# A change to a kernel

A Trainium2 kernel in raw Bass. Each change is traced through the code before it is run; then its result is given, and at the end why.

## The inputs

From the reference program:

~~~python
kernel_name = 'mk_perceiver_d1_seqx_r4_b5f116'
~~~

The reference program's inputs, by name, type and shape:

~~~text
x: float32 [2, 256, 256]
ctx_1024: float32 [2, 4096, 256]
mask_1x1xSxS2_bk0: bool [1, 1, 256, 4096]
L0_xattn_wq: float32 [256, 256]
L0_xattn_wk: float32 [256, 256]
L0_xattn_wv: float32 [256, 256]
L0_xattn_wo: float32 [256, 256]
L0_attn_Wq: float32 [256, 256]
L0_attn_bq: float32 [256]
L0_attn_Wk: float32 [256, 256]
L0_attn_bk: float32 [256]
L0_attn_Wv: float32 [256, 256]
L0_attn_bv: float32 [256]
L0_ffn_gate_w: float32 [256, 8]
L0_ffn_gate_up_w: float32 [8, 256, 1024]
L0_ffn_down_w: float32 [8, 512, 256]
~~~

## The kernel

This version passes the check below. Parts that the changes do not touch are left out, as marked.

~~~python
from contextlib import ExitStack
import concourse.bass as bass
from concourse import mybir
F32 = mybir.dt.float32
F32R = mybir.dt.float32r
BF16 = mybir.dt.bfloat16
I32 = mybir.dt.int32
U8 = mybir.dt.uint8
ALU = mybir.AluOpType
ACT = mybir.ActivationFunctionType
AX = mybir.AxisListType.X
P = 128
B, Q, E, S = 2, 256, 256, 4096
H, D = 16, 16
NH = B * H
T = B * Q // P
KIN = E // P
CK = 512
NC = S // CK
KT = S // P
UNITS = 8
UK = S // UNITS
UT = UK // P
STEPS = NH * UNITS
GROUP = 16
NE, F = 8, 512
FT = F // P
PARTS = 3
STACK = 6 * D
ROWS = STACK + PARTS
LEAD_A = 14
# ... lines 32 to 37 stand in the diff
LOADS = 6
def perceiver_block(nc, x, ctx_in, mask_q, mask_k, wq, wk, wv, wo, sq, bq, sk, bk, sv, bv, gate_w, up_w, down_w, out):
    k_parts = nc.dram_tensor("k_parts", (PARTS, NH, D, S), BF16, kind="Internal").ap()
    q_parts = nc.dram_tensor("q_parts", (PARTS, NH, D, Q), BF16, kind="Internal").ap()
    with ExitStack() as ctx:
        def sb(name, shape, dt=F32):
            return ctx.enter_context(nc.sbuf_tensor(name, shape, dt))
        def sem(name):
            return ctx.enter_context(nc.semaphore(name))
        V = sb("V", [P, NH, KT, D])
        qst = sb("qst", [P, SLOTS, Q], BF16)
        xs = sb("xs", [P, T, E])
        xn = sb("xn", [P, T, E])
# ... lines 51 to 56 stand in the diff
        ident = sb("ident", [P, P])
        ident_bf = sb("ident_bf", [P, P], BF16)
        fold = sb("fold", [P, 32])
        stats = sb("stats", [P, T, 6])
        mean_var = sb("mean_var", [P, T, 2])
        var_eps = sb("var_eps", [P, T])
        rstd = sb("rstd", [P, T])
        neg_half = sb("neg_half", [P, T])
        bias_qk = sb("bias_qk", [P, 2, KIN])
        bias_v = sb("bias_v", [1, E])
        ones_row = sb("ones_row", [1, P])
        group_bias = sb("group_bias", [P, P // GROUP, GROUP])
        w_g = sb("w_g", [P, KIN, NE])
# ... lines 70 to 73 left out
        with ExitStack() as phase:
            def of_phase(name, shape, dt=F32):
                return phase.enter_context(nc.sbuf_tensor(name, shape, dt))
            ctx_raw = of_phase("ctx_raw", [P, 2, KIN, CK])
            ctx_high = of_phase("ctx_high", [P, 2, KIN, CK], F32R)
            ctx_low = of_phase("ctx_low", [P, 2, KIN, CK], F32R)
            kp = of_phase("kp", [P, 2, PARTS, CK], BF16)
            rest = of_phase("rest", [P, 2, CK])
            w_high = of_phase("w_high", [P, 2, KIN, E], F32R)
            w_low = of_phase("w_low", [P, 2, KIN, E], F32R)
        with ExitStack() as phase:
# ... lines 85 to 88 left out
            Vh = of_phase("Vh", [P, 2, KT, 32])
            unused = of_phase("unused", [P, 2, UK], BF16)
            kst_early = of_phase("kst_early", [P, 2, S], BF16)
            mask_bias = of_phase("mask_bias", [P, Q // P, S], BF16)
            mask_turned = of_phase("mask_turned", [P, len(PE_UNITS), UT, Q], BF16)
            mask_int = of_phase("mask_int", [P, len(POOL_UNITS), UT, Q], I32)
# ... lines 95 to 100 left out
        with ExitStack() as phase:
            def of_phase(name, shape, dt=F32):
                return phase.enter_context(nc.sbuf_tensor(name, shape, dt))
            xnT_high = of_phase("xnT_high", [P, KIN, B * Q], F32R)
            xnT_low = of_phase("xnT_low", [P, KIN, B * Q], F32R)
            up_high = of_phase("up_high", [P, 2, KIN, 2 * F], F32R)
            up_low = of_phase("up_low", [P, 2, KIN, 2 * F], F32R)
            down_high = of_phase("down_high", [P, 2, FT, E], F32R)
            down_low = of_phase("down_low", [P, 2, FT, E], F32R)
            hid_high = of_phase("hid_high", [P, 2, FT, B * Q], F32R)
            hid_low = of_phase("hid_low", [P, 2, FT, B * Q], F32R)
# ... lines 112 to 120 stand in the diff
        at = half
        q2T = V_flat[:, at:at + 1024].rearrange("p (a t) -> p a t", a=KIN)
        k2T = V_flat[:, at + 1024:at + 2048].rearrange("p (a t) -> p a t", a=KIN)
        v2 = V_flat[:, at + 2048:at + 3072].rearrange("p (t e) -> p t e", t=T)
        attn = V_flat[:, at + 3072:at + 4096].rearrange("p (t e) -> p t e", t=T)
        aT = V_flat[:, at + 4096:at + 5120].rearrange("p (t e) -> p t e", t=T)
        s2 = V_flat[:, at + 5120:at + 5632].rearrange("p (t k) -> p t k", t=T)
        p2 = V_flat[:, at + 5632:at + 6144].rearrange("p (t k) -> p t k", t=T)
        p2T = V_flat[:, at + 6144:at + 6656].rearrange("p (t k) -> p t k", t=T)
        silu = V_flat[:, at + 6656:at + 7680].rearrange("p (s t) -> p s t", s=2)
        hid = V_flat[:, at:at + 1024].rearrange("p (s t) -> p s t", s=2)
        ps_a = ctx.enter_context(nc.psum_tensor("ps_a", [P, 2, 512], F32))
        ps_b = ctx.enter_context(nc.psum_tensor("ps_b", [P, 2, 1024], F32))
        ps_v = ctx.enter_context(nc.psum_tensor("ps_v", [P, 512], F32))
        ps_m = ctx.enter_context(nc.psum_tensor("ps_m", [P, 512], F32))
        BANK = [ps_a[:, 0, :], ps_a[:, 1, :], ps_b[:, 0, 0:512], ps_b[:, 0, 512:1024],
                ps_b[:, 1, 0:512], ps_b[:, 1, 512:1024], ps_v[:, :], ps_m[:, :]]
        max_rows = ps_m[STACK:STACK + PARTS, 0:Q]
        o_cols = ps_m[:, Q:Q + 64].rearrange("p (t d) -> p t d", t=2)
        x_in, wq_in, wk_in, wv_in, wo_in, small_in = (sem(n) for n in ("x_in", "wq_in", "wk_in", "wv_in", "wo_in", "small_in"))
        mask_q_in, mask_k_in, self_in, out_done = (sem(n) for n in ("mask_q_in", "mask_k_in", "self_in", "out_done"))
        ctx_in_s = [sem(f"ctx_in{j}") for j in range(2)]
        k_out = [[sem(f"k_out{b}{e}") for e in range(2)] for b in range(B)]
        q_out = sem("q_out")
# ... lines 145 to 156 stand in the diff
        a_ps, tiles_seen, a_max, chain, neg_ready, rows_ps, rows_ready = (sem(n) for n in ("a_ps", "tiles_seen", "a_max", "chain", "neg_ready", "rows_ps", "rows_ready"))
        b_ps, exp_done, pool_masked, pv_done, vh_ready = (sem(n) for n in ("b_ps", "exp_done", "pool_masked", "pv_done", "vh_ready"))
        oT_ready, o_ps, o_stored = sem("oT_ready"), sem("o_ps"), sem("o_stored")
        attn_ready, aT_ps, aT_ready, wo_ps = (sem(n) for n in ("attn_ready", "aT_ps", "aT_ready", "wo_ps"))
        qk2_ps, qk2_ready, v2_ps, v2_ready = (sem(n) for n in ("qk2_ps", "qk2_ready", "v2_ps", "v2_ready"))
        s2_ps, s2_ready, p2_ready, p2T_ps, p2T_ready, o2_ps = (sem(n) for n in ("s2_ps", "s2_ready", "p2_ready", "p2T_ps", "p2T_ready", "o2_ps"))
        gate_ps, gate_sub, gate_exp = sem("gate_ps"), sem("gate_sub"), sem("gate_exp")
        xnT_high_ready, xnT_split = sem("xnT_high_ready"), sem("xnT_split")
        up_high_ready, up_split, down_high_ready, down_split = (sem(n) for n in ("up_high_ready", "up_split", "down_high_ready", "down_split"))
# ... lines 166 to 171 stand in the diff
            for b in range(B):
                for e in range(2):
                    sp.sem_inc(k_out[b][e], 1)
            sp.dma_start(w_raw[:, 0], wk).then_inc(wk_in, 16)
            sp.dma_start(ctx_raw[:, 0], ctx_in[0]).then_inc(ctx_in_s[0], 16)
            sp.dma_start(w_raw[:, 1], wv).then_inc(wv_in, 16)
            sp.dma_start(ctx_raw[:, 1], ctx_in[1]).then_inc(ctx_in_s[1], 16)
            sp.dma_start(xs[:], x.rearrange("(t p) e -> p t e", p=P)).then_inc(x_in, 16)
            sp.dma_start(raw_k, mask_k.rearrange("(t p) q -> p t q", p=P)).then_inc(mask_k_in, 16)
            sp.dma_start(raw_q, mask_q.rearrange("(t p) k -> p t k", p=P)).then_inc(mask_q_in, 16)
            sp.dma_start(w_q[:], wq).then_inc(wq_in, 16)
            sp.dma_start(w_o[:], wo).then_inc(wo_in, 16)
            sp.dma_start(bias_qk[:, 0, :], bq).then_inc(small_in, 16)
# ... lines 185 to 198 stand in the diff
                sp.dma_start(kst[slot][80:96, :], k_parts[0, n]).then_inc(stack_in[slot], 16)
# ... lines 200 to 225 stand in the diff
            for n in range(2, SLOTS):
                load_stacks(n, n)
            with sp.Fori(0, NH // SLOTS - 1) as i:
                for slot in range(SLOTS):
                    n = sp.snap(i * SLOTS + (SLOTS + slot))
                    sp.wait_ge(b_ps, i * (SLOTS * UNITS) + (slot + 1) * UNITS)
                    load_stacks(n, slot)
# ... lines 233 to 236 left out
            sp.wait_ge(vh_ready, H)
# ... lines 238 to 253 left out
        def _(pool):
            for e in range(2):
                pool.sem_inc(kl_ready[e], 1)
            pool.memset(neg_half[:], -0.5).then_inc(pool_consts, 1)
            pool.memset(ident[:], 0.0).then_inc(pool_consts, 1)
            pool.memset(fold[:], 0.0).then_inc(pool_consts, 1)
            pool.memset(group_bias[:], 0.0).then_inc(pool_consts, 1)
            pool.wait_ge(pool_consts, 4)
            pool.affine_select(out=ident[:], in_=ident[:], compare_op=ALU.not_equal, fill=1.0, base=0,
                               pattern=[[-1, P]], channel_multiplier=1).then_inc(consts, 1)
# ... lines 264 to 274 stand in the diff
                                   pattern=[[-1, 32]], channel_multiplier=1).then_inc(pool_consts, 1)
                pool.wait_ge(pool_consts, 5 + g)
            pool.affine_select(out=group_bias[:], in_=group_bias[:], compare_op=ALU.is_ge, fill=-BIG, base=0,
                               pattern=[[-GROUP, P // GROUP], [0, GROUP]], channel_multiplier=1).then_inc(pool_consts, 1)
            pool.wait_ge(pool_consts, 9)
            pool.affine_select(out=group_bias[:], in_=group_bias[:], compare_op=ALU.is_ge, fill=-BIG, base=GROUP - 1,
                               pattern=[[GROUP, P // GROUP], [0, GROUP]], channel_multiplier=-1).then_inc(consts, 1)
# ... lines 282 to 300 stand in the diff
                        pool.wait_ge(exp_done, n * UNITS + (u + 1))
                        tile = probs[:, u % 4, :]
                        keep = mask_int[:, POOL_UNITS.index(u)].rearrange("p k q -> p (k q)")
                        pool.tensor_tensor(tile.bitcast(I32), tile.bitcast(I32), keep, ALU.mult).then_inc(pool_masked, 1)
            rstds(1)
            def low_weights(base, e):
                s = e % 2
                pool.wait_ge(up_high_ready, base + (e + 1))
                pool.tensor_tensor(up_low[:, s], up_sb[:, s], up_high[:, s].bitcast(F32), ALU.subtract).then_inc(up_split, 1)
                pool.wait_ge(down_high_ready, base + (e + 1))
                pool.tensor_tensor(down_low[:, s], down_sb[:, s], down_high[:, s].bitcast(F32),
                                   ALU.subtract).then_inc(down_split, 1)
            low_weights(0, 0)
            rstds(2)
            low_weights(0, 1)
            with pool.Fori(0, NE // 2 - 1) as i:
                for j in range(2):
                    low_weights(i * 2, j + 2)
        @block.scalar
# ... lines 320 to 365 stand in the diff
                act.wait_ge(b_ps, base + g + 1)
                if g >= 4:
                    act.wait_ge(pv_done, base + (g - 3))
                act.activation(probs[:, g % 4, :], ps_b[:, g % 2, :], ACT.Exp).then_inc(exp_done, 1)
            def copy_rows(base, n):
                act.wait_ge(rows_ps, base + n + 1)
                act.activation(qst[STACK:ROWS, n % SLOTS, :], max_rows, ACT.Copy).then_inc(rows_ready, 1)
            def copy_oT(base, n):
                act.wait_ge(pv_done, base * UNITS + UNITS * (n + 1))
                if n >= 2:
                    act.wait_ge(o_ps, base + (n - 1))
# ... lines 377 to 387 stand in the diff
                if s % UNITS == 4 and s // UNITS + 1 < NH:
                    copy_rows(heads, s // UNITS + 1)
                if s + LEAD_B < STEPS:
                    exp_unit(base, s + LEAD_B)
                if s % UNITS == 6 and s // UNITS + 1 < NH:
                    n = s // UNITS + 1
                    if n >= 2:
                        act.wait_ge(pv_done, base + UNITS * (n - 1))
                    copy_vh(heads + n, n % 2)
            for s in range(FIRST):
                step(0, 0, s)
            body = SLOTS * UNITS
# ... lines 400 to 405 left out
            def high_up(base, e):
# ... lines 407 to 410 left out
                act.activation(up_high[:, s], up_sb[:, s], ACT.Copy).then_inc(up_high_ready, 1)
            def high_down(base, e):
# ... lines 413 to 416 left out
                act.activation(down_high[:, s], down_sb[:, s], ACT.Copy).then_inc(down_high_ready, 1)
            for t in range(T):
                act.wait_ge(aT_ps, t + 1)
                act.activation(aT[:, t, :], BANK[t][:, 0:E], ACT.Copy).then_inc(aT_ready, 1)
# ... lines 421 to 433 left out
            for t in range(T):
                act.wait_ge(p2T_ps, t + 1)
                act.activation(p2T[:, t, :], BANK[t][:, 256:384], ACT.Copy).then_inc(p2T_ready, 1)
# ... lines 437 to 441 left out
            for t in range(T):
                act.wait_ge(xnT_ready, 2 * T + t + 1)
            act.activation(xnT_high[:], xnT[:], ACT.Copy).then_inc(xnT_high_ready, 1)
            def gates(base, e):
                for f in range(FT):
                    act.wait_ge(up_ps, base * FT + (FT * e + f + 1))
                    act.activation(silu[:, f % 2, :], BANK[2 * (f % 2)], ACT.Silu).then_inc(silu_ready, 1)
                    act.wait_ge(hid_ready, base * FT + (FT * e + f + 1))
                    act.activation(hid_high[:, e % 2, f, :], hid[:, f % 2, :], ACT.Copy).then_inc(hid_high_ready, 1)
# ... lines 451 to 458 left out
        def _(dve):
            count = [0]
            def link(ins):
                count[0] += 1
                ins.then_inc(dve_own, 1)
                dve.wait_ge(dve_own, count[0])
            def mark(ins):
                count[0] += 1
                ins.then_inc(dve_own, 1)
            def layer_norm(n):
                for t in range(T):
                    mark(dve.bn_stats(stats[:, t, :], xs[:, t, :]))
                dve.wait_ge(dve_own, count[0])
                for t in range(T):
                    mark(dve.bn_aggr(mean_var[:, t, :], stats[:, t, :]))
                dve.wait_ge(dve_own, count[0])
                dve.tensor_scalar(var_eps[:], mean_var[:, :, 1], EPS, None, ALU.add).then_inc(var_ready, 1)
                dve.wait_ge(rstd_ready, n + 1)
                for t in range(T):
# ... lines 478 to 545 stand in the diff
                    dve.wait_ge(a_ps, base * 2 + (2 * a + t + 1))
                    dve.sem_inc(tiles_seen, 1)
                    dve.tensor_tensor_reduce(unused[:, t, :], ps_a[:, t, :], mask_bias[:, t, u * UK:(u + 1) * UK],
                                             1.0, -BIG, ALU.add, ALU.max,
                                             unit_max[:, n % 2, t, u:u + 1]).then_inc(a_max, 1)
            def negate_max(heads, n):
# ... lines 552 to 556 left out
                dve.tensor_scalar(neg_parts[:, p, :, 0], head_max[:, p, :], -1.0, None, ALU.mult).then_inc(chain, 1)
                dve.wait_ge(chain, heads * 4 + (4 * n + 2))
                dve.scalar_tensor_tensor(neg_rest[:, p, :], head_max[:, p, :], -1.0, neg_parts[:, p, :, 0],
                                         ALU.mult, ALU.subtract).then_inc(chain, 1)
# ... lines 561 to 563 left out
                dve.tensor_tensor(neg_parts[:, p, :, 2], neg_rest[:, p, :], neg_parts[:, p, :, 1],
                                  ALU.subtract).then_inc(neg_ready, 1)
            def store_o(heads, n):
                dve.wait_ge(o_ps, heads + n + 1)
                dve.tensor_copy(O[:, heads + n, :, :], o_cols[:, :, 0:D + 1]).then_inc(o_stored, 1)
# ... lines 569 to 646 left out
            def hidden(base, e):
                for f in range(FT):
                    dve.wait_ge(silu_ready, base * FT + (FT * e + f + 1))
                    dve.tensor_tensor(hid[:, f % 2, :], silu[:, f % 2, :], BANK[2 * (f % 2) + 1],
                                      ALU.mult).then_inc(hid_ready, 1)
                    dve.wait_ge(hid_high_ready, base * FT + (FT * e + f + 1))
                    dve.tensor_tensor(hid_low[:, e % 2, f, :], hid[:, f % 2, :], hid_high[:, e % 2, f, :].bitcast(F32),
                                      ALU.subtract).then_inc(hid_split, 1)
            def add_expert(base, e):
                for t in range(T):
                    dve.wait_ge(down_ps, base * T + (T * e + t + 1))
                    dve.scalar_tensor_tensor(xs[:, t, :], BANK[4 + t][:, 0:E], wgt[:, base + e, t:t + 1],
                                             xs[:, t, :], ALU.mult, ALU.add).then_inc(summed, 1)
            dve.wait_ge(xnT_high_ready, 1)
            dve.tensor_tensor(xnT_low[:], xnT[:], xnT_high[:].bitcast(F32), ALU.subtract).then_inc(xnT_split, 1)
# ... lines 662 to 670 left out
        def _(pe):
            def transpose_xn(n, first_bank):
                for t in range(T):
                    pe.wait_ge(xn_ready, T * n + t + 1)
                    for a in range(KIN):
                        ins = pe.transpose(BANK[first_bank + t][:, a * P:(a + 1) * P], xn[:, t, a * P:(a + 1) * P],
                                           ident[:])
                    ins.then_inc(xnT_ps, 1)
            def product(out, high, low, to_high, to_low, start, stop):
# ... lines 680 to 721 stand in the diff
                if u == 0:
                    pe.wait_ge(stack_in[slot], base * (16 * LOADS // (SLOTS * UNITS)) + 16 * LOADS * (n // SLOTS + 1))
                for t in range(2):
                    if a >= 1:
                        pe.wait_ge(a_max, base * 2 + (2 * a + t - 1))
                    pe.matmul(ps_a[:, t, :], qst[0:STACK, slot, t * P:(t + 1) * P],
                              kst[slot][0:STACK, u * UK:(u + 1) * UK], start=True, stop=True).then_inc(a_ps, 1)
            def turn_max(heads, n):
# ... lines 730 to 732 left out
                for t in range(2):
                    ins = pe.matmul(ps_m[STACK:STACK + PARTS, t * P:(t + 1) * P], neg_parts[:, n % 2, t, 0:PARTS],
                                    ident_bf[:], start=True, stop=True)
                ins.then_inc(rows_ps, 1)
            def scores(base, heads, g):
                n, u = g // UNITS, g % UNITS
                slot = n % SLOTS
                if u == 0:
                    pe.wait_ge(rows_ready, heads + n + 1)
                    if slot >= 2:
                        pe.wait_ge(ones_set, 2)
# ... lines 744 to 750 left out
                for k in range(UT):
                    key = u * UK + k * P
                    ins = pe.matmul(ps_b[:, g % 2, k * Q:(k + 1) * Q], kst[slot][0:ROWS, key:key + P],
                                    qst[0:ROWS, slot, :], start=u not in PE_UNITS, stop=True,
                                    skip_group_check=u in PE_UNITS)
                ins.then_inc(b_ps, 1)
            def values(base, heads, g):
                n, u = g // UNITS, g % UNITS
                if u in POOL_UNITS:
                    masked = n * len(POOL_UNITS) + POOL_UNITS.index(u) + 1
                    pe.wait_ge(pool_masked, heads * len(POOL_UNITS) + masked)
# ... lines 762 to 767 left out
                for k in range(UT):
                    ins = pe.matmul(ps_v[32 * k:32 * k + 32, 0:Q], Vh[:, n % 2, u * UT + k, :],
                                    probs[:, g % 4, k * Q:(k + 1) * Q], start=(u == 0), stop=(u == UNITS - 1))
                ins.then_inc(pv_done, 1)
            def fold_o(heads, n):
                pe.wait_ge(oT_ready, heads + n + 1)
                for t in range(2):
# ... lines 775 to 784 stand in the diff
                scores_for_max(0, a)
            turn_max(0, 0)
            for a in range(UNITS, LEAD_A):
                scores_for_max(0, a)
            for g in range(LEAD_B):
                scores(0, 0, g)
            def step(base, heads, s):
                n = s // UNITS
                if s + LEAD_A < STEPS:
                    scores_for_max(base, s + LEAD_A)
                if s % UNITS == 2 and s >= UNITS:
# ... lines 796 to 812 left out
            for t in range(T):
                pe.wait_ge(attn_ready, t + 1)
                for a in range(KIN):
                    ins = pe.transpose(BANK[t][:, a * P:(a + 1) * P], attn[:, t, a * P:(a + 1) * P], ident[:])
                ins.then_inc(aT_ps, 1)
            for t in range(T):
                pe.wait_ge(aT_ready, t + 1)
                for a in range(KIN):
                    ins = pe.matmul(BANK[4 + t][:, 0:E], aT[:, t, a * P:(a + 1) * P], w_o[:, a, :],
                                    start=(a == 0), stop=(a == KIN - 1))
                ins.then_inc(wo_ps, 1)
            transpose_xn(1, 0)
            pe.wait_ge(self_in, 48)
            pe.wait_ge(xnT_ready, 2 * T)
            for m, w in enumerate((self_w[:, 0], self_w[:, 1])):
                for e in range(KIN):
                    for a in range(KIN):
                        ins = pe.matmul(BANK[4 + 2 * m + e], w[:, a, e * P:(e + 1) * P], xnT[:, a, :],
# ... lines 831 to 838 left out
            for t in range(T):
                for e in range(KIN):
                    ins = pe.matmul(BANK[4 + t][:, 0:P], q2T[:, e, t * P:(t + 1) * P], k2T[:, e, t * P:(t + 1) * P],
# ... lines 842 to 852 left out
            for t in range(T):
                for a in range(KIN):
                    ins = pe.matmul(ps_m[:, t * NE:(t + 1) * NE], xnT[:, a, t * P:(t + 1) * P], w_g[:, a, :],
                                    start=(a == 0), stop=(a == KIN - 1))
            ins.then_inc(gate_ps, 1)
            def up(base, e):
                pe.wait_ge(up_split, base + (e + 1))
                for f in range(FT):
                    if e or f >= 2:
                        pe.wait_ge(hid_ready, base * FT + (FT * e + f - 1))
                    for m in range(2):
                        for a in range(KIN):
                            col = m * F + f * P
                            ins = product(BANK[2 * (f % 2) + m], up_high[:, e % 2, a, col:col + P],
                                          up_low[:, e % 2, a, col:col + P], xnT_high[:, a, :], xnT_low[:, a, :],
                                          a == 0, a == KIN - 1)
                    ins.then_inc(up_ps, 1)
            def down(base, e):
# ... lines 871 to 873 left out
                for t in range(T):
                    for f in range(FT):
                        cols = slice(t * P, (t + 1) * P)
                        ins = product(BANK[4 + t][:, 0:E], hid_high[:, e % 2, f, cols], hid_low[:, e % 2, f, cols],
                                      down_high[:, e % 2, f, :], down_low[:, e % 2, f, :], f == 0, f == FT - 1)
                    ins.then_inc(down_ps, 1)
# ... lines 880 to 889 left out
def kernel(x, ctx_1024, mask_1x1xSxS2_bk0, L0_xattn_wq, L0_xattn_wk, L0_xattn_wv, L0_xattn_wo, L0_attn_Wq,
           L0_attn_bq, L0_attn_Wk, L0_attn_bk, L0_attn_Wv, L0_attn_bv, L0_ffn_gate_w, L0_ffn_gate_up_w,
           L0_ffn_down_w):
    import numpy as np
    import concourse.bacc as bacc
    from concourse.bass_utils import run_bass_kernel_spmd
# ... lines 896 to 905 stand in the diff
        "gate_w": L0_ffn_gate_w, "up_w": ups, "down_w": L0_ffn_down_w,
    }
    arrays = {name: np.ascontiguousarray(a) for name, a in arrays.items()}
    nc = bacc.Bacc("TRN2", target_bir_lowering=False, num_devices=1)
    args = {name: nc.dram_tensor(name, a.shape, mybir.dt.from_np(a.dtype), kind="ExternalInput").ap()
            for name, a in arrays.items()}
    out = nc.dram_tensor("out", (B * Q, E), F32, kind="ExternalOutput").ap()
    perceiver_block(nc, out=out, **args)
    got = run_bass_kernel_spmd(nc, [arrays], core_ids=[0])
    return got.results[0]["out"].reshape(B, Q, E)
~~~

## The check

Each version is built for the chip and then run in the instruction-level simulator with its race detector on. The run must end, and the outputs must be finite and agree with the reference within bounds. A version can fail by a data race, a semaphore race, a deadlock, NaN or inf, wrong values, a read of memory that it has not written, or a refusal by the build. The simulator fills memory that was never written with NaN and refuses most reads of bytes that still belong to an earlier tile.

## Change 1, to the kernel above

~~~diff
--- before.py
+++ after.py
@@ -32,6 +32,7 @@
 LEAD_B = 3
 PE_UNITS = (1, 4, 6)
 POOL_UNITS = tuple(u for u in range(UNITS) if u not in PE_UNITS)
+MASK_SLICE = len(POOL_UNITS) * UT * Q // NC
 BIG = 3.0e38
 EPS = 1e-5
 SLOTS = 4
@@ -51,6 +52,7 @@
         xnT = sb("xnT", [P, KIN, B * Q])
         w_q = sb("w_q", [P, KIN, E])
         w_o = sb("w_o", [P, KIN, E])
+        qp = sb("qp", [P, PARTS, KIN, B * Q], BF16)
         O = sb("O", [P, NH, Q // P, D + 1])
         norm = sb("norm", [P, NH, Q // P])
         any_kept = sb("any_kept", [P, NH, Q // P])
@@ -112,9 +114,10 @@
         V_flat = V[:].rearrange("p h k d -> p (h k d)")
         half = H * KT * D
         w_raw = V_flat[:, half:half + 2 * KIN * E].rearrange("p (w a n) -> p w a n", w=2, a=KIN)
-        qp = V_flat[:, half + 1024:half + 2560].bitcast(BF16).rearrange("p (a e t) -> p a e t", a=PARTS, e=KIN)
         raw_q = V_flat[:, half + 2560:half + 4608].bitcast(U8).rearrange("p (t k) -> p t k", t=Q // P)
         raw_k = V_flat[:, half + 4608:half + 6656].bitcast(U8).rearrange("p (k q) -> p k q", k=KT)
+        raw_k_flat = V_flat[:, half + 4608:half + 6656].bitcast(U8)
+        mask_int_flat = mask_int[:].rearrange("p u k q -> p (u k q)")
         up_sb = V_flat[:, 0:2 * KIN * 2 * F].rearrange("p (s a n) -> p s a n", s=2, a=KIN)
         down_sb = V_flat[:, 4096:4096 + 2 * FT * E].rearrange("p (s a n) -> p s a n", s=2, a=FT)
         self_w = V_flat[:, 6144:6144 + 3 * KIN * E].rearrange("p (w a n) -> p w a n", w=3, a=KIN)
@@ -145,12 +148,12 @@
         stack_in = [sem(f"stack_in{j}") for j in range(SLOTS)]
         up_in = [sem(f"up_in{j}") for j in range(2)]
         down_in = [sem(f"down_in{j}") for j in range(2)]
-        pool_consts, dve_consts, consts, ones_set, dve_own = (sem(n) for n in ("pool_consts", "dve_consts", "consts", "ones_set", "dve_own"))
+        pool_consts, vh_set, consts, ones_set, dve_own = (sem(n) for n in ("pool_consts", "vh_set", "consts", "ones_set", "dve_own"))
         var_ready, rstd_ready, xn_ready, xnT_ps, xnT_ready = (sem(n) for n in ("var_ready", "rstd_ready", "xn_ready", "xnT_ps", "xnT_ready"))
         masks_ready = sem("masks_ready")
         k_ps, kh_ready, km_ready, v_ps = (sem(n) for n in ("k_ps", "kh_ready", "km_ready", "v_ps"))
         w_high_ready, w_split, ctx_high_ready, ctx_split = (sem(n) for n in ("w_high_ready", "w_split", "ctx_high_ready", "ctx_split"))
-        k_rest = [sem(f"k_rest{j}") for j in range(2)]
+        k_rest = sem("k_rest")
         kl_ready = [sem(f"kl_ready{e}") for e in range(2)]
         v_stored = [sem(f"v_stored{j}") for j in range(2)]
         q_ps, q_high, q_split = sem("q_ps"), sem("q_high"), sem("q_split")
@@ -166,6 +169,19 @@
         up_ps, silu_ready, hid_ready, hid_high_ready, hid_split, down_ps, summed = (sem(n) for n in (
             "up_ps", "silu_ready", "hid_ready", "hid_high_ready", "hid_split", "down_ps", "summed"))
         block = ctx.enter_context(nc.Block())
+        def all_chunks(eng, chunk, after_first, after_q):
+            with eng.Fori(0, NC // 2) as i:
+                for c in range(2):
+                    chunk(c, i)
+            after_first()
+            for c in range(NC, NC + 2):
+                chunk(c, 0)
+            after_q()
+            with eng.Fori(0, NC // 2 - 2) as i:
+                for c in range(NC + 2, NC + 4):
+                    chunk(c, i)
+            for c in range(2 * NC - 2, 2 * NC):
+                chunk(c, 0)
         FIRST, LAST = UNITS, STEPS - 3 * UNITS
         @block.sync
         def _(sp):
@@ -185,14 +201,15 @@
             sp.dma_start(bias_qk[:, 1, :], bk).then_inc(small_in, 16)
             sp.dma_start(bias_v[:], bv.rearrange("(o e) -> o e", o=1)).then_inc(small_in, 16)
             sp.dma_start(w_g[:], gate_w.rearrange("(a p) n -> p a n", p=P)).then_inc(small_in, 16)
-            def store_k(b, i, j):
+            def serve_chunk(c, i):
+                b, j = c // NC, c % 2
+                if c < 2 * NC - 2:
+                    sp.wait_ge(ctx_split, i * 2 + (c + 1))
+                    sp.dma_start(ctx_raw[:, j], ctx_in[i * 2 + (c + 2)]).then_inc(ctx_in_s[j], 16)
                 for e in range(2):
-                    sp.wait_ge(kl_ready[e], i * 2 + (NC * b + j + 2))
+                    sp.wait_ge(kl_ready[e], i * 2 + (c + 2))
                     rows = k_parts[:, b * H + e * 8:b * H + e * 8 + 8].rearrange("a h d k -> (h d) a k")
-                    sp.dma_start(rows[:, :, bass.ds((i * 2 + j) * CK, CK)], kp[:, e]).then_inc(k_out[b][e], 16)
-            def load_chunk(b, i, j):
-                sp.wait_ge(ctx_split, i * 2 + (NC * b + j + 1))
-                sp.dma_start(ctx_raw[:, j], ctx_in[i * 2 + (NC * b + j + 2)]).then_inc(ctx_in_s[j], 16)
+                    sp.dma_start(rows[:, :, bass.ds(i * (2 * CK) + (c % NC) * CK, CK)], kp[:, e]).then_inc(k_out[b][e], 16)
             def load_stacks(n, slot):
                 sp.dma_start(kst[slot][0:48, :], k_parts[0:3, n]).then_inc(stack_in[slot], 16)
                 sp.dma_start(kst[slot][48:80, :], k_parts[0:2, n]).then_inc(stack_in[slot], 16)
@@ -200,26 +217,18 @@
                 sp.dma_start(qst[0:48, slot, :], q_parts[0:1, n].broadcast_to([3, D, Q])).then_inc(stack_in[slot], 16)
                 sp.dma_start(qst[48:80, slot, :], q_parts[1:2, n].broadcast_to([2, D, Q])).then_inc(stack_in[slot], 16)
                 sp.dma_start(qst[80:96, slot, :], q_parts[2, n]).then_inc(stack_in[slot], 16)
-            with sp.Fori(0, NC // 2) as i:
-                for j in range(2):
-                    load_chunk(0, i, j)
-                    store_k(0, i, j)
-            for e in range(KIN):
-                sp.wait_ge(q_split, e + 1)
-                for a in range(PARTS):
-                    to = q_parts[a].rearrange("(b h) d q -> (h d) b q", b=B)[e * P:(e + 1) * P]
-                    sp.dma_start(to, qp[:, a, e, :].rearrange("p (b q) -> p b q", b=B)).then_inc(q_out, 16)
-            sp.wait_ge(q_out, 16 * PARTS * KIN)
-            for e in range(2):
-                sp.wait_ge(k_out[0][e], 16 * NC + 1)
-            for n in range(2):
-                load_stacks(n, n)
-            with sp.Fori(0, NC // 2 - 1) as i:
-                for j in range(2):
-                    load_chunk(1, i, j)
-                    store_k(1, i, j)
-            for j in range(2):
-                store_k(1, NC // 2 - 1, j)
+            def serve_q():
+                for e in range(KIN):
+                    sp.wait_ge(q_split, e + 1)
+                    for a in range(PARTS):
+                        to = q_parts[a].rearrange("(b h) d q -> (h d) b q", b=B)[e * P:(e + 1) * P]
+                        sp.dma_start(to, qp[:, a, e, :].rearrange("p (b q) -> p b q", b=B)).then_inc(q_out, 16)
+                sp.wait_ge(q_out, 16 * PARTS * KIN)
+                for e in range(2):
+                    sp.wait_ge(k_out[0][e], 16 * NC + 1)
+                for n in range(2):
+                    load_stacks(n, n)
+            all_chunks(sp, serve_chunk, lambda: None, serve_q)
             sp.wait_ge(v_ps, 2 * B * NC)
             for e in range(2):
                 sp.wait_ge(k_out[1][e], 16 * NC + 1)
@@ -264,11 +273,6 @@
             def rstds(n):
                 pool.wait_ge(var_ready, n + 1)
                 pool.tensor_tensor(rstd[:], var_eps[:], neg_half[:], ALU.pow).then_inc(rstd_ready, 1)
-            pool.wait_ge(mask_k_in, 16)
-            for u in POOL_UNITS:
-                ins = pool.tensor_scalar(mask_int[:, POOL_UNITS.index(u)], raw_k[:, u * UT:(u + 1) * UT, :], 1.0, None,
-                                         ALU.mult)
-            ins.then_inc(masks_ready, 1)
             rstds(0)
             for g in range(4):
                 pool.affine_select(out=fold[:], in_=fold[:], compare_op=ALU.not_equal, fill=1.0, base=-32 * g,
@@ -282,19 +286,21 @@
             pool.wait_ge(consts, 3)
             pool.memset(kst_early[STACK:ROWS, :, :], 1.0).then_inc(ones_set, 1)
             pool.wait_ge(ones_set, 1)
-            for b in range(B):
-                with pool.Fori(0, NC // 2) as i:
-                    for j in range(2):
-                        for e in range(2):
-                            pool.wait_ge(km_ready, i * 4 + (2 * NC * b + 2 * j + e + 1))
-                            pool.tensor_tensor(kp[:, e, 2, :], rest[:, e, :], kp[:, e, 1, :],
-                                               ALU.subtract).then_inc(kl_ready[e], 1)
+            with pool.Fori(0, B * NC) as c:
+                for e in range(2):
+                    pool.wait_ge(km_ready, c * 2 + (e + 1))
+                    pool.tensor_tensor(kp[:, e, 2, :], rest[:, e, :], kp[:, e, 1, :], ALU.subtract).then_inc(kl_ready[e], 1)
             pool.wait_ge(v_ps, 2 * B * NC)
             for e in range(2):
+                pool.wait_ge(kl_ready[e], B * NC + 1)
                 pool.wait_ge(k_out[1][e], 16 * NC + 1)
+            pool.memset(Vh[:], 0.0).then_inc(vh_set, 1)
+            pool.wait_ge(vh_set, 1)
+            pool.memset(Vh[:, :, :, D:D + 1], 1.0).then_inc(vh_set, 1)
+            pool.wait_ge(vh_set, 2)
             pool.memset(kst_late[STACK:ROWS, :, :], 1.0).then_inc(ones_set, 1)
             pool.wait_ge(ones_set, 2)
-            pool.wait_ge(masks_ready, 2 + NC)
+            pool.wait_ge(masks_ready, 2 * NC + 1)
             with pool.Fori(0, NH) as n:
                 for u in range(UNITS):
                     if u in POOL_UNITS:
@@ -320,46 +326,50 @@
         def _(act):
             act.wait_ge(consts, 1)
             act.activation(ident_bf[:], ident[:], ACT.Copy).then_inc(consts, 1)
-            def high_chunk(c, i, j):
+            def high_chunk(c, i):
+                j = c % 2
                 act.wait_ge(ctx_in_s[j], i * 16 + 16 * (c // 2 + 1))
                 act.activation(ctx_high[:, j], ctx_raw[:, j], ACT.Copy).then_inc(ctx_high_ready, 1)
-            def split_k(b, i, j, split_next):
+            def split_k(c, i):
+                b, j = c // NC, c % 2
                 for e in range(2):
-                    act.wait_ge(k_ps, i * 4 + (2 * NC * b + 2 * j + e + 1))
-                    act.wait_ge(k_out[b][e], i * 32 + (16 * j + 1))
-                    act.activation(kp[:, e, 0, :], BANK[2 * j + e], ACT.Copy).then_inc(kh_ready, 1)
+                    act.wait_ge(k_ps, i * 4 + (2 * c + e + 1))
+                    act.wait_ge(k_out[b][e], i * 32 + (16 * (c % NC) + 1))
+                    act.activation(kp[:, e, 0, :], BANK[e], ACT.Copy).then_inc(kh_ready, 1)
                 for e in range(2):
-                    act.wait_ge(k_rest[j], i * 2 + (NC * b + e + 2))
+                    act.wait_ge(k_rest, i * 4 + (2 * c + e + 2))
                     act.activation(kp[:, e, 1, :], rest[:, e, :], ACT.Copy).then_inc(km_ready, 1)
-                if split_next:
-                    act.wait_ge(v_ps, i * 4 + 2 * (NC * b + j + 1))
-                    high_chunk(NC * b + j + 2, i, j)
+                if b == 0:
+                    part = bass.ds(i * (2 * MASK_SLICE) + c * MASK_SLICE, MASK_SLICE)
+                    act.activation(mask_int_flat[:, part], raw_k_flat[:, bass.ds(
+                        i * (2 * MASK_SLICE) + (c * MASK_SLICE + len(PE_UNITS) * UT * Q), MASK_SLICE)],
+                        ACT.Copy).then_inc(masks_ready, 1)
+                if c < 2 * NC - 2:
+                    act.wait_ge(v_ps, i * 4 + 2 * (c + 1))
+                    high_chunk(c + 2, i)
             for w, arrived in enumerate((wk_in, wv_in)):
                 act.wait_ge(arrived, 16)
                 act.activation(w_high[:, w], w_raw[:, w], ACT.Copy).then_inc(w_high_ready, 1)
-                high_chunk(w, 0, w)
-            with act.Fori(0, NC // 2) as i:
-                for j in range(2):
-                    split_k(0, i, j, True)
+                high_chunk(w, 0)
+            act.wait_ge(mask_k_in, 16)
+            def turn_x():
+                for k in range(T // 2):
+                    act.wait_ge(xnT_ps, 2 * (k + 1))
+                    act.activation(xnT[:, :, k * 2 * P:(k + 1) * 2 * P].rearrange("p a (t q) -> p t a q", t=2),
+                                   BANK[6 + k].rearrange("p (t a q) -> p t a q", t=2, a=KIN), ACT.Copy).then_inc(xnT_ready, 2)
+            def high_q():
+                for e in range(KIN):
+                    act.wait_ge(q_ps, e + 1)
+                    act.activation(qp[:, 0, e, :], BANK[6 + e], ACT.Copy, scale=float(D) ** -0.5).then_inc(q_high, 1)
+                for e in range(2):
+                    act.wait_ge(k_out[0][e], 16 * NC + 1)
+            all_chunks(act, split_k, turn_x, high_q)
             def copy_xnT(n, first_bank):
                 for t in range(T):
                     act.wait_ge(xnT_ps, T * n + t + 1)
                     act.activation(xnT[:, :, t * P:(t + 1) * P],
                                    BANK[first_bank + t][:, 0:E].rearrange("p (a q) -> p a q", a=KIN),
                                    ACT.Copy).then_inc(xnT_ready, 1)
-            copy_xnT(0, 0)
-            for e in range(KIN):
-                act.wait_ge(q_ps, e + 1)
-                if e == 0:
-                    act.wait_ge(k_out[0][0], 16 * NC + 1)
-                act.activation(qp[:, 0, e, :], BANK[4 + e], ACT.Copy, scale=float(D) ** -0.5).then_inc(q_high, 1)
-            for e in range(2):
-                act.wait_ge(k_out[0][e], 16 * NC + 1)
-            with act.Fori(0, NC // 2 - 1) as i:
-                for j in range(2):
-                    split_k(1, i, j, True)
-            for j in range(2):
-                split_k(1, NC // 2 - 1, j, False)
             def copy_vh(n, p):
                 act.activation(Vh[:, p, :, 0:D], V[:, n], ACT.Copy).then_inc(vh_ready, 1)
             def exp_unit(base, g):
@@ -377,11 +387,14 @@
                 act.activation(oT[:, n % 2, :], ps_v[:, 0:Q], ACT.Copy).then_inc(oT_ready, 1)
             for b in range(2):
                 act.wait_ge(v_stored[b], 2 * NC + 1)
-            act.wait_ge(dve_consts, 2)
-            copy_vh(0, 0)
+            for e in range(2):
+                act.wait_ge(kl_ready[e], B * NC + 1)
+                act.wait_ge(k_out[1][e], 16 * NC + 1)
             copy_rows(0, 0)
             for g in range(LEAD_B):
                 exp_unit(0, g)
+            act.wait_ge(vh_set, 2)
+            copy_vh(0, 0)
             def step(base, heads, s):
                 if s % UNITS == 0 and s > 0:
                     copy_oT(heads, s // UNITS - 1)
@@ -478,68 +491,56 @@
                     dve.tensor_scalar(xn[:, t, :], xs[:, t, :], mean_var[:, t, 0:1], rstd[:, t:t + 1],
                                       ALU.subtract, ALU.mult).then_inc(xn_ready, 1)
             for j in range(2):
-                dve.sem_inc(k_rest[j], 1)
                 dve.sem_inc(v_stored[j], 1)
+            dve.sem_inc(k_rest, 1)
             dve.sem_inc(summed, 1)
-            def low_chunk(c, i, j):
+            def low_chunk(c, i):
                 dve.wait_ge(ctx_high_ready, i * 2 + (c + 1))
-                dve.tensor_tensor(ctx_low[:, j], ctx_raw[:, j], ctx_high[:, j].bitcast(F32),
+                dve.tensor_tensor(ctx_low[:, c % 2], ctx_raw[:, c % 2], ctx_high[:, c % 2].bitcast(F32),
                                   ALU.subtract).then_inc(ctx_split, 1)
-            def store_kv(b, i, j, split_next):
+            def store_kv(c, i):
+                b, j = c // NC, c % 2
                 for e in range(2):
-                    dve.wait_ge(kh_ready, i * 4 + (2 * NC * b + 2 * j + e + 1))
-                    dve.wait_ge(kl_ready[e], i * 2 + (NC * b + j + 1))
-                    dve.tensor_tensor(rest[:, e, :], BANK[2 * j + e], kp[:, e, 0, :],
-                                      ALU.subtract).then_inc(k_rest[j], 1)
+                    dve.wait_ge(kh_ready, i * 4 + (2 * c + e + 1))
+                    dve.wait_ge(kl_ready[e], i * 2 + (c + 1))
+                    dve.tensor_tensor(rest[:, e, :], BANK[e], kp[:, e, 0, :],
+                                      ALU.subtract).then_inc(k_rest, 1)
                 for v in range(2):
-                    dve.wait_ge(v_ps, i * 4 + (2 * NC * b + 2 * j + v + 1))
-                    to = V[:, b * H:(b + 1) * H, bass.ds(i * 8 + (4 * j + 2 * v), 2), :]
-                    dve.tensor_copy(to, BANK[4 + 2 * j + v].rearrange("p (k h d) -> p h k d", k=2, h=H)
+                    dve.wait_ge(v_ps, i * 4 + (2 * c + v + 1))
+                    to = V[:, b * H:(b + 1) * H, bass.ds(i * 8 + (4 * (c % NC) + 2 * v), 2), :]
+                    dve.tensor_copy(to, BANK[2 + 2 * j + v].rearrange("p (k h d) -> p h k d", k=2, h=H)
                                     ).then_inc(v_stored[j], 1)
-                if split_next:
-                    low_chunk(NC * b + j + 2, i, j)
+                if c < 2 * NC - 2:
+                    low_chunk(c + 2, i)
+                if b == 0:
+                    keys = bass.ds(i * (2 * CK) + c * CK, CK)
+                    dve.tensor_scalar(mask_bias[:, :, keys], raw_q[:, :, keys], BIG, -BIG, ALU.mult,
+                                      ALU.add).then_inc(masks_ready, 1)
             for w in range(2):
                 dve.wait_ge(w_high_ready, w + 1)
                 dve.tensor_tensor(w_low[:, w], w_raw[:, w], w_high[:, w].bitcast(F32), ALU.subtract).then_inc(w_split, 1)
-                low_chunk(w, 0, w)
+                low_chunk(w, 0)
             dve.wait_ge(x_in, 16)
             layer_norm(0)
             dve.wait_ge(mask_k_in, 16)
             for u in PE_UNITS:
-                ins = dve.tensor_scalar(mask_turned[:, PE_UNITS.index(u)], raw_k[:, u * UT:(u + 1) * UT, :], BIG, -BIG,
+                ins = dve.tensor_scalar(mask_turned[:, PE_UNITS.index(u)], raw_k[:, PE_UNITS.index(u) * UT:(PE_UNITS.index(u) + 1) * UT, :], BIG, -BIG,
                                         ALU.mult, ALU.add)
             ins.then_inc(masks_ready, 1)
             dve.wait_ge(mask_q_in, 16)
-            with dve.Fori(0, NC // 2) as i:
-                for j in range(2):
-                    store_kv(0, i, j, True)
-                    keys = bass.ds((i * 2 + j) * CK, CK)
-                    dve.tensor_scalar(mask_bias[:, :, keys], raw_q[:, :, keys], BIG, -BIG, ALU.mult,
-                                      ALU.add).then_inc(masks_ready, 1)
-            for e in range(KIN):
-                dve.wait_ge(q_high, e + 1)
-                dve.wait_ge(kl_ready[e], NC + 1)
-                rest_q = rest[:, e, :]
-                link(dve.scalar_tensor_tensor(rest_q, BANK[4 + e], float(D) ** -0.5, qp[:, 0, e, :],
-                                              ALU.mult, ALU.subtract))
-                link(dve.tensor_copy(qp[:, 1, e, :], rest_q))
-                dve.tensor_tensor(qp[:, 2, e, :], rest_q, qp[:, 1, e, :], ALU.subtract).then_inc(q_split, 1)
+            def split_q():
+                for e in range(KIN):
+                    dve.wait_ge(q_high, e + 1)
+                    rest_q = xn[:, 2 * e:2 * e + 2, :].rearrange("p t e -> p (t e)")
+                    link(dve.scalar_tensor_tensor(rest_q, BANK[6 + e], float(D) ** -0.5, qp[:, 0, e, :],
+                                                  ALU.mult, ALU.subtract))
+                    link(dve.tensor_copy(qp[:, 1, e, :], rest_q))
+                    dve.tensor_tensor(qp[:, 2, e, :], rest_q, qp[:, 1, e, :], ALU.subtract).then_inc(q_split, 1)
+            all_chunks(dve, store_kv, lambda: dve.wait_ge(masks_ready, 2 * NC + 1), split_q)
             for n in range(NE):
                 ins = dve.memset(rank[:, n:n + 1], float(NE - n))
             mark(ins)
             mark(dve.memset(ones_row[:], 1.0))
-            dve.wait_ge(q_out, 16 * PARTS * KIN)
-            with dve.Fori(0, NC // 2 - 1) as i:
-                for j in range(2):
-                    store_kv(1, i, j, True)
-            for j in range(2):
-                store_kv(1, NC // 2 - 1, j, False)
-            for e in range(2):
-                dve.wait_ge(kl_ready[e], B * NC + 1)
-                dve.wait_ge(k_out[1][e], 16 * NC + 1)
-            dve.memset(Vh[:], 0.0).then_inc(dve_consts, 1)
-            dve.wait_ge(dve_consts, 1)
-            dve.memset(Vh[:, :, :, D:D + 1], 1.0).then_inc(dve_consts, 1)
             def maxima(base, a):
                 u, n = a % UNITS, a // UNITS
                 for t in range(2):
@@ -680,42 +681,43 @@
                 pe.matmul(out, high, to_high, start=start, stop=False)
                 pe.matmul(out, high, to_low, start=False, stop=False)
                 return pe.matmul(out, low, to_high, start=False, stop=stop)
-            def project_kv(b):
-                with pe.Fori(0, NC // 2) as i:
-                    for j in range(2):
-                        pe.wait_ge(ctx_split, i * 2 + (NC * b + j + 1))
-                        pe.wait_ge(k_rest[j], i * 2 + (NC * b + 1))
-                        for e in range(2):
-                            for a in range(KIN):
-                                cols = slice(e * P, (e + 1) * P)
-                                ins = product(BANK[2 * j + e], w_high[:, 0, a, cols], w_low[:, 0, a, cols],
-                                              ctx_high[:, j, a, :], ctx_low[:, j, a, :], a == 0, a == KIN - 1)
-                            ins.then_inc(k_ps, 1)
-                        pe.wait_ge(v_stored[j], i * 2 + (NC * b + 1))
-                        for v in range(2):
-                            for k in range(2):
-                                for a in range(KIN):
-                                    keys = slice((2 * v + k) * P, (2 * v + k + 1) * P)
-                                    ins = product(BANK[4 + 2 * j + v][:, k * E:(k + 1) * E],
-                                                  ctx_high[:, j, a, keys], ctx_low[:, j, a, keys],
-                                                  w_high[:, 1, a, :], w_low[:, 1, a, :], a == 0, a == KIN - 1)
-                            ins.then_inc(v_ps, 1)
+            def project_kv(c, i):
+                j = c % 2
+                pe.wait_ge(ctx_split, i * 2 + (c + 1))
+                pe.wait_ge(k_rest, i * 4 + (2 * c + 1))
+                for e in range(2):
+                    for a in range(KIN):
+                        cols = slice(e * P, (e + 1) * P)
+                        ins = product(BANK[e], w_high[:, 0, a, cols], w_low[:, 0, a, cols],
+                                      ctx_high[:, j, a, :], ctx_low[:, j, a, :], a == 0, a == KIN - 1)
+                    ins.then_inc(k_ps, 1)
+                pe.wait_ge(v_stored[j], i * 2 + (2 * (c // 2) + 1))
+                for v in range(2):
+                    for k in range(2):
+                        for a in range(KIN):
+                            keys = slice((2 * v + k) * P, (2 * v + k + 1) * P)
+                            ins = product(BANK[2 + 2 * j + v][:, k * E:(k + 1) * E],
+                                          ctx_high[:, j, a, keys], ctx_low[:, j, a, keys],
+                                          w_high[:, 1, a, :], w_low[:, 1, a, :], a == 0, a == KIN - 1)
+                    ins.then_inc(v_ps, 1)
+            def turn_x():
+                for t in range(T):
+                    pe.wait_ge(xn_ready, t + 1)
+                    for a in range(KIN):
+                        at = ((t % 2) * KIN + a) * P
+                        ins = pe.transpose(BANK[6 + t // 2][:, at:at + P], xn[:, t, a * P:(a + 1) * P], ident[:])
+                    ins.then_inc(xnT_ps, 1)
+            def project_q():
+                pe.wait_ge(wq_in, 16)
+                pe.wait_ge(xnT_ready, T)
+                for e in range(KIN):
+                    for a in range(KIN):
+                        ins = pe.matmul(BANK[6 + e], w_q[:, a, e * P:(e + 1) * P], xnT[:, a, :],
+                                        start=(a == 0), stop=(a == KIN - 1))
+                    ins.then_inc(q_ps, 1)
             pe.wait_ge(w_split, 2)
             pe.wait_ge(consts, 1)
-            project_kv(0)
-            for j in range(2):
-                pe.wait_ge(k_rest[j], NC + 1)
-                pe.wait_ge(v_stored[j], NC + 1)
-            transpose_xn(0, 0)
-            pe.wait_ge(wq_in, 16)
-            pe.wait_ge(xnT_ready, T)
-            for e in range(KIN):
-                for a in range(KIN):
-                    ins = pe.matmul(BANK[4 + e], w_q[:, a, e * P:(e + 1) * P], xnT[:, a, :],
-                                    start=(a == 0), stop=(a == KIN - 1))
-                ins.then_inc(q_ps, 1)
-            pe.wait_ge(q_split, KIN)
-            project_kv(1)
+            all_chunks(pe, project_kv, turn_x, project_q)
             def scores_for_max(base, a):
                 n, u = a // UNITS, a % UNITS
                 slot = n % SLOTS
@@ -775,10 +777,10 @@
                     ins = pe.matmul(o_cols[:, t, 0:D + 1], oT[:, n % 2, t * P:(t + 1) * P], fold[:, 0:D + 1],
                                     start=True, stop=True)
                 ins.then_inc(o_ps, 1)
+            pe.wait_ge(k_rest, 2 * B * NC + 1)
             for j in range(2):
-                pe.wait_ge(k_rest[j], B * NC + 1)
                 pe.wait_ge(v_stored[j], B * NC + 1)
-            pe.wait_ge(masks_ready, 2 + NC)
+            pe.wait_ge(masks_ready, 2 * NC + 1)
             pe.wait_ge(consts, 3)
             pe.wait_ge(ones_set, 1)
             for a in range(UNITS):
@@ -896,10 +898,12 @@
     def turned(w):
         return np.asarray(w).T.reshape(KIN, P, E).transpose(1, 0, 2)
     mask = np.asarray(mask_1x1xSxS2_bk0).reshape(Q, S)
+    units = mask.T.reshape(UNITS, UK, Q)
+    turned_mask = np.concatenate([units[u] for u in PE_UNITS + POOL_UNITS])
     chunks = np.asarray(ctx_1024).reshape(B * NC, CK, KIN, P).transpose(0, 3, 2, 1)
     ups = np.asarray(L0_ffn_gate_up_w).reshape(NE, KIN, P, 2 * F).transpose(0, 2, 1, 3)
     arrays = {
-        "x": np.asarray(x).reshape(B * Q, E), "ctx_in": chunks, "mask_q": mask, "mask_k": mask.T,
+        "x": np.asarray(x).reshape(B * Q, E), "ctx_in": chunks, "mask_q": mask, "mask_k": turned_mask,
         "wq": turned(L0_xattn_wq), "wk": turned(L0_xattn_wk), "wv": turned(L0_xattn_wv), "wo": turned(L0_xattn_wo),
         "sq": turned(L0_attn_Wq), "bq": np.asarray(L0_attn_bq).reshape(KIN, P).T, "sk": turned(L0_attn_Wk), "bk": np.asarray(L0_attn_bk).reshape(KIN, P).T,
         "sv": turned(L0_attn_Wv), "bv": L0_attn_bv,
~~~

### Trace

1. Hunks in order.
 - `MASK_SLICE` is added.
 - `qp` becomes its own tensor, [P, 3, 2, 512] BF16.
 - Flat views of `raw_k` and `mask_int` appear.
 - `dve_consts` becomes `vh_set`, and `k_rest` becomes one semaphore.
 - `all_chunks` orders the 16 chunks on SP, ACT, DVE and PE.
 - SP gets `serve_chunk` and `serve_q`.
 - Pool loses the int mask and gains the `Vh` memsets.
 - ACT gets `split_k(c, i)`, the mask slices, `turn_x` and `high_q`.
 - ACT also gets new waits before `copy_rows`.
 - DVE gets `store_kv(c, i)` and `split_q`, with `rest_q` in `xn`.
 - PE puts K in banks 0-1, V in banks 2-5, and x and q in banks 6-7.
 - The host reorders `mask_k`.

2. Space. `qp` adds 3*2*512*2 = 6144 bytes per partition. Phase two prints 8192+2048+16384+16384+6144+20480 bytes besides the tensors left out (lines 85-88 and 95-100), so the total cannot be formed. No printed line shows an overflow.

3. Does `all_chunks` cover each chunk once? NC = 8. The first loop has i = 0..3 and c = 0,1, giving 0..7. Then `after_first`, chunks 8 and 9, `after_q`, i = 0..1 with c = 10,11 giving 10..13, then 14 and 15. Each of the sixteen occurs once, in the same order on four engines. Pool's `Fori(0, B * NC)` has the same order.

4. Context loads. `serve_chunk(c)` waits for `ctx_split` at c+1, then loads chunk c+2 into slot c%2. ACT's `high_chunk(10, 0)` waits for 16*(10//2+1) = 96, and chunk 10 is the sixth load of slot 0. For `high_chunk(12, i)` the value is 112+16i, the seventh and then the eighth load. The previous user of a slot is finished by `ctx_split`. The counts hold.

5. Masks. MASK_SLICE = 5*4*256/8 = 640. Trips write 0..639 up to 4480..5119 of `mask_int`. They read `raw_k` from 3*4*256 = 3072 up to 8191. The host puts the PE units first, so both halves match, and a u8-to-int32 Copy of 0 or 1 is exact. DVE gives 1 + 8 increments to `masks_ready` and ACT gives 8, total 17. `dve.wait_ge(masks_ready, 2 * NC + 1)` stands before chunk 8 overwrites the upper half of V, which closes the overlay with `raw_q` and `raw_k`.

6. K banks. PE for chunk c waits for `k_rest` at 2c+1: the initial 1 plus two per earlier chunk. For c = 8 that is 17, so banks 0-1 have been read by DVE, and by ACT before it through `kh_ready`. ACT's wait for `rest` is 2c+e+2: 18 and 19 at c = 8. V banks use `v_stored[j]` at 2*(c//2)+1, which is 9 at c = 8, after four chunks of two copies. These orders are sound.

7. Who protects `kp`? It has no double buffer over chunks: `kp[:, e]` is stored by `sp.dma_start(rows[...], kp[:, e]).then_inc(k_out[b][e], 16)` and rewritten in the next chunk by `act.activation(kp[:, e, 0, :], BANK[e], ACT.Copy)`. The guard is `act.wait_ge(k_out[b][e], i * 32 + (16 * (c % NC) + 1))`.
 - c = 0: value 1, the initial increment; nothing earlier exists.
 - c = 7 (c = 1, i = 3): 96+17 = 113 = 1+16*7 on `k_out[0][e]`, so seven stores have landed.
 - c = 8: b = 1 and c % NC = 0, so the wait is on `k_out[1][e]` for 1. `sp.sem_inc(k_out[b][e], 1)` meets that at the start. The store of chunk 7 signals `k_out[0][e]`, which this wait does not look at.

8. Is there another wait on `k_out[0]` before chunk 8? The removed code had `act.wait_ge(k_out[0][e], 16 * NC + 1)` between the two batches. The new code has it inside `high_q`, which is `after_q` and runs after chunks 8 and 9. The `after_first` slot on ACT is `turn_x`, with only `xnT_ps` waits. No direct guard remains.

9. Does some chain order it indirectly?
 - `k_ps` at 17 comes from PE after `ctx_split` at 9 and `k_rest` at 17. `ctx_split` 9 is `low_chunk(8)`, run at chunk 6.
 - `k_rest` 17 needs DVE on chunk 7, which needs `kl_ready` of chunk 6 only.
 - ACT at the end of chunk 7 runs `high_chunk(9)` and waits for the load of chunk 9. SP issues that load before it waits for chunk 7's `kl_ready` and issues the stores.
 - `xnT_ps` depends on `xn_ready`, and DVE's masks wait depends on ACT and DVE alone.
 
 None contains completion of the chunk 7 stores. The Trainium skill's page "DMA: Bandwidth & Descriptors" says that only the full completion increment tells that a transfer is done, and nothing here consumes it. So ACT's write of `kp[:, 0, 0, :]` for chunk 8 is unordered with the DMA read of the same bytes for chunk 7, and likewise for e = 1. This is a data race in SBUF.

10. Chunk 9 waits for `k_out[1][e]` at 17, the store of chunk 8, which is right. From chunk 10 on, `high_q` has also waited for batch 0. The gap is only at the batch boundary.

11. The q path. PE turns x into banks 6-7 and ACT copies two tiles per bank after `xnT_ps` 2 and 4, adding 2 each to reach T = 4. PE then projects into banks 6-7. `split_q` writes `xn` after `q_high`, which follows the transposes. SP waits for `q_split`; DVE, ACT and PE reach their parts without needing SP's chunk 10. No cycle is seen.

12. `Vh` on Pool: `v_ps` 32, both `kl_ready` at 17 and both `k_out[1]` at 129 stand before the memset. ACT's `copy_vh(0, 0)` waits for `vh_set` 2. `probs` writes come after ACT's own waits for `v_stored`, `kl_ready` and `k_out[1]`. DVE's `unused` writes follow `a_ps`, which PE gives after all projections. These accesses are ordered.

13. Weighing. The one fault found is at chunk 8, where ACT may overwrite `kp` while the chunk 7 stores still read it. No semaphore orders the pair on any schedule, so the detector should meet it before any value comparison. No deadlock or illegal operand was found. The forecast is a data race on `kp`.

Verdict before the run: it fails with a data race (chance of passing: 4 in 100).

### Result

The version failed with a data race.

~~~text
RaceCondition: Single-core race (core 0)
WRITE(kp) without proper synchronization with prior op READ(kp) that updates k_out00 to 129, but this WRITE only waited on k_out00 >= 113. The prior op is SDMA packets on HWDGE queue of SP (qSPDynamicHW) engines 0,1,2,3,4,5,6,7,8,9,10,11,12,13,14,15 (#34 on engine 0).
Prior Instruction I-111 :  SP DMACopy out=[dt.bfloat16@k_parts_set:R[SP_tmp_109][[4096, 128], [2097152, 3], [1, 512]], R64[SP_bcreg1_lo:SP_bcreg1_hi]] in=[dt.bfloat16@kp_set:[[3072, 128], [512, 3], [1, 512]], R64[SP_bcreg1_lo:SP_bcreg1_hi]] queue=qSPDynamicHW mode=Copy oob_is_err=True cce_op=AluOpType.bypass single_packet=False ant_dge_precooked=True  update:S[k_out00]+=16
Current Instruction I-623 : ACT Activation wait:S[k_out10]>=1 out=[dt.bfloat16@kp_set:[[3072, 128], [1, 512]]] in=[dt.float32@ps_a_set:[[1024, 128], [1, 512]], 0, 1, 0] func=ActivationFunctionType.Copy  update:S[kh_ready]++1
~~~

## Trying a fix

Steps 7 to 9 found this fault. READ I-111 is the `kp` store raising `k_out00` to 129; WRITE I-623 is ACT's `kp[:, 0, 0, :]` copy for chunk 8, covered only to 113. The existing waits for 129 belong in ACT's `turn_x`, before that chunk, for both `e`.

~~~diff
--- before.py
+++ after.py
@@ -358,10 +358,10 @@
                     act.activation(xnT[:, :, k * 2 * P:(k + 1) * 2 * P].rearrange("p a (t q) -> p t a q", t=2),
                                    BANK[6 + k].rearrange("p (t a q) -> p t a q", t=2, a=KIN), ACT.Copy).then_inc(xnT_ready, 2)
+                for e in range(2):
+                    act.wait_ge(k_out[0][e], 16 * NC + 1)
             def high_q():
                 for e in range(KIN):
                     act.wait_ge(q_ps, e + 1)
                     act.activation(qp[:, 0, e, :], BANK[6 + e], ACT.Copy, scale=float(D) ** -0.5).then_inc(q_high, 1)
-                for e in range(2):
-                    act.wait_ge(k_out[0][e], 16 * NC + 1)
             all_chunks(act, split_k, turn_x, high_q)
             def copy_xnT(n, first_bank):
~~~

Before chunk 8, ACT now waits for both counts of 129, so all sixteen batch 0 stores have finished reading `kp`. ACT has already given chunk 7's `km_ready`, so Pool and SP can finish those stores without ACT, and no cycle arises. No count or space changes. The remaining risk is a later fault hidden by this one, in overlays among left-out lines; the printed handoffs of `Vh`, banks 6-7 and `xn` recount correctly. Chance of passing: 87 in 100.

The patched version passed the check.

The patched version passed, so with the waits in `turn_x` the race on `kp` is gone and no later fault shows in the simulator; it was not run on a chip. The patch cures the fault by moving two waits. The order of calls in `all_chunks` is kept. ACT now waits for both `e` before its chunk 8 copies begin. The waits could also stand in `split_k`, each before its own copy, which would let the `e` = 0 copy run beside the last `e` = 1 store.

## Why change 1 failed

The rule is that an engine may rewrite a buffer only once each DMA that still has it to read is known complete, here by its full completion count. What the full completion count means comes from the DMA page of the Trainium skill. Before the change, `act.wait_ge(k_out[0][e], 16 * NC + 1)` stood ahead of the first `split_k(1, ...)`. A chip has no other order either, so chunk 7 rows in `k_parts` could take chunk 8 values. How often that would happen was not run.

The trace in hindsight. The forecast was right, and by the true cause. Steps 7 to 9 decided it, and they hold.

Step 2 left the space sum open because of left-out lines. The build accepted this version, which settles it. Step 12 judged `probs` and `unused` without the overlay that the left-out allocations complete. The patched version passed with those orders unchanged, so the simulator found no fault there. The trace named no second fault, and the run of the patched version showed none.

To carry over. When separate batch loops are fused and each batch has its own completion semaphore for a shared buffer, check the first trip of the new batch: a wait that proves the previous batch's last DMA complete, such as one for its full count on that batch's semaphore, must be ordered before the write, on the writing engine or through a chain of waits that reaches it.
